# A change to a kernel

A Trainium2 kernel in raw Bass for eight cores. Each change is traced through the code before it is run; then its result is given, and at the end why.

## The inputs

From the reference program:

~~~python
kernel_name = 'mk_prb_d1_jaxref_2048_5848e3'
def setup_inputs(seed: int = 0):
    np.random.seed(seed)
    _w = jnp.asarray
    def _L0_attn_setup():
        import jax, jax.numpy as jnp
        import numpy as np
        HIDDEN = 2048
        NUM_HEADS = 16
        HEAD_DIM = HIDDEN // NUM_HEADS
        SCALE = HEAD_DIM ** (-0.5)
        key = jax.random.key(seed)
        ks = jax.random.split(key, 5)
        B, S = (2, 2048)
        init = HIDDEN ** (-0.5)
        return {'hidden_states': jax.random.normal(ks[0], (B, S, HIDDEN), dtype=jnp.float32), 'Wq': jax.random.normal(ks[1], (HIDDEN, HIDDEN), dtype=jnp.float32) * init, 'Wk': jax.random.normal(ks[2], (HIDDEN, HIDDEN), dtype=jnp.float32) * init, 'Wv': jax.random.normal(ks[3], (HIDDEN, HIDDEN), dtype=jnp.float32) * init, 'Wo': jax.random.normal(ks[4], (HIDDEN, HIDDEN), dtype=jnp.float32) * init}
    _L0_attn_in = _L0_attn_setup()
    def _L0_ffn_setup():
        import jax, jax.numpy as jnp
        import numpy as np
        B_, S, D = (4, 4096, 2048)
        OUT = 2048
        E, R = (8, 16)
        ALPHA = 32.0
        SCALING = ALPHA / R
        key = jax.random.key(seed)
        ks = jax.random.split(key, 6)
        x = jax.random.normal(ks[0], (B_, S, D), dtype=jnp.float32)
        W_base = jax.random.normal(ks[1], (OUT, D), dtype=jnp.float32) * D ** (-0.5)
        b_base = jax.random.normal(ks[2], (OUT,), dtype=jnp.float32) * 0.01
        router_W = jax.random.normal(ks[3], (E, D), dtype=jnp.float32) * D ** (-0.5)
        A = jax.random.normal(ks[4], (E, R, D), dtype=jnp.float32) * D ** (-0.5)
        Bw = jax.random.normal(ks[5], (E, OUT, R), dtype=jnp.float32) * 0.02
        return {'x': x, 'W_base': W_base, 'b_base': b_base, 'router_W': router_W, 'A': A, 'Bw': Bw}
    _L0_ffn_in = _L0_ffn_setup()
    _d = {
        "L0_attn_hidden_states": _L0_attn_in["hidden_states"],
        "L0_attn_Wq": _L0_attn_in["Wq"],
        "L0_attn_Wk": _L0_attn_in["Wk"],
        "L0_attn_Wv": _L0_attn_in["Wv"],
        "L0_attn_Wo": _L0_attn_in["Wo"],
        "L0_ffn_W_base": _L0_ffn_in["W_base"],
        "L0_ffn_b_base": _L0_ffn_in["b_base"],
        "L0_ffn_router_W": _L0_ffn_in["router_W"],
        "L0_ffn_A": _L0_ffn_in["A"],
        "L0_ffn_Bw": _L0_ffn_in["Bw"],
    }
    _x0 = _d["L0_attn_hidden_states"]
    _d["L0_attn_hidden_states"] = jax.random.normal(jax.random.fold_in(jax.random.key(seed), 1), (4, 2048, 2048), dtype=_x0.dtype)
    del _x0
    return _d
~~~

## The kernel

This version passes the check below.

~~~python
import numpy as np
import ml_dtypes
import concourse.bass as bass
import concourse.mybir as mybir
from contextlib import ExitStack
from concourse.bass_utils import run_bass_kernel_spmd
F32 = mybir.dt.float32
BF16 = mybir.dt.bfloat16
AF = mybir.ActivationFunctionType
ALU = mybir.AluOpType
AX = mybir.AxisListType
D = 2048
S = 2048
SO = 1024
H = 16
E = 8
R = 16
NC_ = 16
TW = 256
NX = S // TW
XT = NC_ * TW
NT = S // 128
ER = E * R
AW = ER + E
WC = NC_ * 128
SCALE = 128.0 ** -0.5
SHIFT = -24.0
EPS = 1e-5
LAG = 3
NP = 5
BY_ROW = (5, 6, 7)
PRO = (("V", 0), ("V", 1), ("V", 2), ("V", 3), ("K", 0), ("Q", 0), ("V", 4), ("V", 5), ("V", 6), ("V", 7), ("K", 1),
       ("Q", 1), ("V", 8), ("V", 9), ("V", 10), ("V", 11), ("K", 2), ("V", 12), ("V", 13), ("V", 14), ("K", 3),
       ("V", 15))
def pro_evicted(m):
    n = sum(kind == "V" for kind, _ in PRO[:m + 1])
    return n, m + 1 - n
def slot_units(h):
    if h < 15:
        units = [("K", s, 16) for s in range(4)] + [("Q", s, 16) for s in range(2)]
        if h < 12:
            units += [("V", 4 * (h % 4) + i, 16) for i in range(4)]
        return units
    return [("A", t, 4) for t in range(8)] + [("B", 0, 16), ("T", 0, 2), ("B", 1, 16)]
def ticks_after(h, t):
    total = sum(u[2] for u in slot_units(h))
    steps = 15 if 12 <= h < 15 else 16
    return min(total, -(-total * (t + 1) // steps))
def units_ending(h, t):
    out, at = [], 0
    before = ticks_after(h, t - 1) if t > 0 else 0
    for i, u in enumerate(slot_units(h)):
        at += u[2]
        if before < at <= ticks_after(h, t):
            out.append(i)
    return out
UNITS_BEFORE = [sum(10 if k < 12 else 6 for k in range(h)) for h in range(16)]
def turn(h, t):
    return 16 * h + t + max(h - 1, 0) + (1 if h >= 1 and t >= 2 else 0)
def sum_turn(h):
    return 16 * (h + 1) + 2 + h if h < 15 else turn(15, 15) + 1
def build():
    nc = bass.Bass("TRN2", target_bir_lowering=False)
    x_d = nc.dram_tensor("x", [NX, 128, NC_, TW], F32, kind="ExternalInput").ap()
    wq_d = nc.dram_tensor("wq", [H, 128, WC], F32, kind="ExternalInput").ap()
    wk_d = nc.dram_tensor("wk", [H, 128, WC], F32, kind="ExternalInput").ap()
    wv_d = nc.dram_tensor("wv", [4, 4, 128, WC], F32, kind="ExternalInput").ap()
    wo_d = nc.dram_tensor("wo", [NC_, 128, WC], F32, kind="ExternalInput").ap()
    wb_d = nc.dram_tensor("wb", [NC_, 128, WC], F32, kind="ExternalInput").ap()
    aw_d = nc.dram_tensor("aw", [128, NC_ * AW], F32, kind="ExternalInput").ap()
    bw_d = nc.dram_tensor("bw", [ER, D], F32, kind="ExternalInput").ap()
    bb_d = nc.dram_tensor("bb", [128, NC_], F32, kind="ExternalInput").ap()
    eye_d = nc.dram_tensor("eye", [128, 128], BF16, kind="ExternalInput").ap()
    xt_d = nc.dram_tensor("xt", [len(BY_ROW), 128, 2, D], F32, kind="ExternalInput").ap()
    y_d = nc.dram_tensor("y", [D, SO], F32, kind="ExternalOutput").ap()
    with ExitStack() as top:
        EC = top.enter_context
        def sb(name, shape, dt):
            return EC(nc.sbuf_tensor(name, shape, dt))
        xn_s = sb("xn_s", [128, NX * XT], BF16)
        attn_s = sb("attn_s", [128, H * SO], BF16)
        v_s = sb("v_s", [128, 2 * NT * 512], BF16)
        w_s = sb("w_s", [128, 8 * WC], BF16)
        k_s = sb("k_s", [128, 2 * S], BF16)
        q_s = sb("q_s", [128, 2 * SO], BF16)
        p_s = sb("p_s", [128, NP * SO], BF16)
        sum_s = sb("sum_s", [128, 2 * SO], BF16)
        rec_s = sb("rec_s", [128, SO], F32)
        aw_s = sb("aw_s", [128, NC_ * AW], BF16)
        bw_s = sb("bw_s", [ER, D], BF16)
        hm_s = sb("hm_s", [128, SO], BF16)
        ht_s = sb("ht_s", [128, SO], BF16)
        eye_s = sb("eye_s", [128, 128], BF16)
        mean_s = sb("mean_s", [128, 128], BF16)
        ones_s = sb("ones_s", [128, 128], BF16)
        comb_s = sb("comb_s", [128, 128], BF16)
        r_s = sb("r_s", [128, NT], F32)
        warm_s = sb("warm_s", [128, 1], F32)
        bn_s = sb("bn_s", [128, 2 * 4 * 6], F32)
        mv_s = sb("mv_s", [128, 2 * 2 * len(BY_ROW)], F32)
        lt_s = sb("lt_s", [128, 2], F32)
        ac_s = sb("ac_s", [128, 3], F32)
        dm_s = sb("dm_s", [128, TW], BF16)
        dr_s = sb("dr_s", [128, TW], BF16)
        bb_s = sb("bb_s", [128, NC_], F32)
        mx_s = sb("mx_s", [128, 8], F32)
        mk_s = sb("mk_s", [128, 8 * E], F32)
        c_s = sb("c_s", [128, 3], F32)
        sq_s = attn_s[:, 0:2 * XT]
        scr = attn_s[:, 2 * XT:2 * XT + 16 * TW]
        mp_s = scr[:, 0:2 * TW]
        sp_s = scr[:, 2 * TW:4 * TW]
        ln_s = scr[:, 4 * TW:6 * TW].bitcast(F32)
        mb_s = scr[:, 6 * TW:8 * TW]
        rb_s = scr[:, 8 * TW:16 * TW]
        xt_s = (attn_s[:, 12 * 1024:16 * 1024], attn_s[:, XT:2 * XT])
        stg_s = v_s[:, 0:NT * 512].bitcast(F32)
        P0 = EC(nc.psum_tensor("P0", [128, 1024], F32))
        P1 = EC(nc.psum_tensor("P1", [128, 1024], F32))
        PAV = EC(nc.psum_tensor("PAV", [128, 1024], F32))
        PPJ = EC(nc.psum_tensor("PPJ", [128, 1024], F32))
        PS = (P0, P1)
        def bank(b):
            return (P0, P1, PAV, PPJ)[b // 2][:, (b % 2) * 512:(b % 2 + 1) * 512]
        def sem(name):
            return EC(nc.semaphore(name))
        d_x = [sem(f"d_x{i}") for i in range(2 * NX)]
        d_xt = [sem(f"d_xt{i}") for i in range(len(BY_ROW))]
        d_x2 = [sem(f"d_x2{i}") for i in range(4)]
        d_w0 = [sem(f"d_w0{i}") for i in range(2)]
        d_wv = [sem(f"d_wv{i}") for i in range(4)]
        d_wk = [sem(f"d_wk{i}") for i in range(2)]
        d_wq = [sem(f"d_wq{i}") for i in range(2)]
        d_wo = [sem(f"d_wo{i}") for i in range(8)]
        d_xr = [sem(f"d_xr{i}") for i in range(4)]
        d_y = [sem(f"d_y{i}") for i in range(4)]
        d_aw, d_bw, d_bb, d_eye = (sem(n) for n in ("d_aw", "d_bw", "d_bb", "d_eye"))
        s_bn, s_mv, s_dm, s_dr, s_c2, a_lt, a_rt, a_ac, a_mv = (
            sem(n) for n in ("s_bn", "s_mv", "s_dm", "s_dr", "s_c2", "a_lt", "a_rt", "a_ac", "a_mv"))
        s_const, s_mp, s_mean, s_cen, s_sp, s_r, s_kq, s_xn, s_ev, s_rt, s_coll, s_norm, s_y = (
            sem(n) for n in ("s_const", "s_mp", "s_mean", "s_cen", "s_sp", "s_r", "s_kq", "s_xn", "s_ev", "s_rt",
                             "s_coll", "s_norm", "s_y"))
        a_warm, a_sq, a_ln, a_rstd, a_ev, a_turn, a_rec = (
            sem(n) for n in ("a_warm", "a_sq", "a_ln", "a_rstd", "a_ev", "a_turn", "a_rec"))
        t_m1, t_m2, t_s1, t_s2, t_r, t_pro, t_unit, t_sc, t_av, t_sum, t_base, t_y = (
            sem(n) for n in ("t_m1", "t_m2", "t_s1", "t_s2", "t_r", "t_pro", "t_unit", "t_sc", "t_av", "t_sum",
                             "t_base", "t_y"))
        xn4 = xn_s[:].rearrange("p (t c k) -> p t c k", c=NC_, k=TW)
        def xslice(c, s):
            return xn4[:, 2 * s:2 * s + 2, c, :]
        def xtok(c, t):
            o = (t // 2) * XT + c * TW + (t % 2) * 128
            return xn_s[:, o:o + 128]
        def two(ap):
            return ap.rearrange("p (a b) -> p a b", b=TW)
        def wslot(i):
            return w_s[:, i * WC:(i + 1) * WC]
        def wk(h, c):
            return wslot(4 + 2 * (h % 2))[:, c * 128:(c + 1) * 128]
        def wq(h, c):
            return wslot(5 + 2 * (h % 2))[:, c * 128:(c + 1) * 128]
        def wv(c):
            return w_s[:, c * 512:(c + 1) * 512]
        def kbuf(h):
            return k_s[:, (h % 2) * S:(h % 2 + 1) * S]
        def qbuf(h):
            return q_s[:, (h % 2) * SO:(h % 2 + 1) * SO]
        def vbuf(g, t):
            o = ((g % 2) * NT + t) * 512
            return v_s[:, o:o + 512]
        def pbuf(i):
            return p_s[:, (i % NP) * SO:(i % NP + 1) * SO]
        def sumbuf(h):
            return sum_s[:, (h % 2) * SO:(h % 2 + 1) * SO]
        def ybank(u):
            return bank(((6, 7), (0, 1), (2, 3), (4, 5))[u // 2 % 4][u % 2])
        def xres(u):
            return stg_s[:, (u % 4) * 512:(u % 4 + 1) * 512]
        def yout(u):
            return stg_s[:, (4 + u % 4) * 512:(5 + u % 4) * 512]
        block = EC(nc.Block())
        @block.sync
        def _(e):
            e.dma_start(out=eye_s[:], in_=eye_d).then_inc(d_eye, 16)
            e.dma_start(out=bb_s[:], in_=bb_d).then_inc(d_bb, 16)
            for u in range(32):
                j, s = u // 2, u % 2
                if u == 0:
                    e.wait_ge(t_av, 16 * 12)
                if u >= 4:
                    e.wait_ge(s_y, u - 3)
                e.dma_start(out=two(xres(u)), in_=x_d[2 * s:2 * s + 2, :, j, :].rearrange("t p k -> p t k")
                            ).then_inc(d_xr[u % 4], 16)
        @block.gpsimd
        def _(e):
            def load_x(i):
                for half in range(2):
                    o = i * XT + half * (XT // 2)
                    e.dma_start(out=xn_s[:, o:o + XT // 2].rearrange("p (c k) -> p c k", k=TW),
                                in_=x_d[i, :, half * 8:half * 8 + 8, :]).then_inc(d_x[2 * i + half], 16)
            def load_wv(g):
                for part in range(4):
                    e.dma_start(out=wslot(part), in_=wv_d[g, part]).then_inc(d_wv[part], 16)
            def load_wkq(h):
                e.dma_start(out=wslot(4 + 2 * (h % 2)), in_=wk_d[h]).then_inc(d_wk[h % 2], 16)
                e.dma_start(out=wslot(5 + 2 * (h % 2)), in_=wq_d[h]).then_inc(d_wq[h % 2], 16)
            def load_wo(n):
                src = (wb_d, wo_d)[n % 2][n // 2]
                e.dma_start(out=wslot(n % 8), in_=src).then_inc(d_wo[n % 8], 16)
            load_x(0)
            load_x(1)
            for k in range(2):
                e.dma_start(out=wslot(0)[:, k * 1024:(k + 1) * 1024], in_=wv_d[0, 0][:, k * 1024:(k + 1) * 1024]
                            ).then_inc(d_w0[k], 16)
            for part in range(1, 4):
                e.dma_start(out=wslot(part), in_=wv_d[0, part]).then_inc(d_wv[part], 16)
            load_wkq(0)
            for k in range(4):
                o = 2 * XT + k * (XT // 4)
                e.dma_start(out=xn_s[:, o:o + XT // 4].rearrange("p (c k) -> p c k", k=TW),
                            in_=x_d[2, :, 4 * k:4 * k + 4, :]).then_inc(d_x2[k], 16)
            load_x(3)
            load_x(4)
            for k, i in enumerate(BY_ROW):
                if k == 1:
                    e.wait_ge(t_s1, 4)
                if k == 2:
                    e.wait_ge(s_mv, 2)
                e.dma_start(out=xt_s[k % 2].rearrange("p (t w) -> p t w", w=D), in_=xt_d[k]).then_inc(d_xt[k], 16)
                load_x(i)
            load_wkq(1)
            e.dma_start(out=bw_s[:], in_=bw_d).then_inc(d_bw, 16)
            e.dma_start(out=aw_s[:], in_=aw_d).then_inc(d_aw, 16)
            e.wait_ge(t_pro, len(PRO))
            load_wv(1)
            for h in range(2, H):
                if h >= 3:
                    e.wait_ge(t_unit, UNITS_BEFORE[h - 3] + 6)
                if h == 15:
                    e.wait_ge(t_unit, UNITS_BEFORE[12])
                    for n in range(4):
                        load_wo(n)
                load_wkq(h)
                if h in (6, 10):
                    e.wait_ge(t_unit, UNITS_BEFORE[h - 2])
                    load_wv((h + 2) // 4)
            for n in range(4, 32):
                if n == 4:
                    e.wait_ge(t_unit, UNITS_BEFORE[14])
                if n == 6:
                    e.wait_ge(t_unit, UNITS_BEFORE[15])
                if n >= 8 and n % 2 == 0:
                    e.wait_ge(t_base, (n - 8) // 2 + 1)
                if n >= 8 and n % 2 == 1:
                    e.wait_ge(t_y, n - 7)
                load_wo(n)
        @block.vector
        def _(e):
            e.memset(mean_s[:], 1.0 / D)
            e.memset(ones_s[:], 1.0)
            e.memset(comb_s[:], 1.0 / 32)
            e.memset(c_s[:, 0:1], SHIFT)
            e.memset(c_s[:, 1:2], EPS)
            e.memset(c_s[:, 2:3], 0.0).then_inc(s_const, 1)
            def xchunks(i, half):
                o = i * XT + half * (XT // 2)
                return xn_s[:, o:o + XT // 2].rearrange("p (c k) -> p c k", k=TW)
            def rows(buf, i):
                return buf[:, i * TW:(i + 1) * TW].unsqueeze(1).to_broadcast([128, NC_ // 2, TW])
            def mean_parts(i):
                e.wait_ge(t_m1, i - 2)
                if i >= 4:
                    e.wait_ge(t_m2, i)
                e.tensor_copy(mp_s[:, 0:TW], bank(0)[:, 0:TW]).then_inc(s_mp, 1)
                e.wait_ge(s_mp, 2 * i - 5)
                e.tensor_sub(mp_s[:, TW:2 * TW], bank(0)[:, 0:TW], mp_s[:, 0:TW]).then_inc(s_mp, 1)
            def centre(i):
                e.wait_ge(t_m2, i + 1)
                if i >= 2:
                    e.wait_ge(s_cen, 2 * i - 2)
                e.tensor_copy(mb_s[:, (i % 2) * TW:(i % 2 + 1) * TW], bank(1)[:, 0:TW]).then_inc(s_mean, 1)
                e.wait_ge(s_mean, i + 1)
                if i == 2:
                    for k in range(4):
                        part = xn_s[:, 2 * XT + k * (XT // 4):2 * XT + (k + 1) * (XT // 4)].rearrange(
                            "p (c k) -> p c k", k=TW)
                        e.tensor_sub(part, part, mb_s[:, 0:TW].unsqueeze(1).to_broadcast([128, 4, TW])
                                     ).then_inc(s_cen if k % 2 else s_c2, 1)
                    return
                for half in range(2):
                    if i in BY_ROW:
                        e.wait_ge(d_x[2 * i + half], 16)
                    e.tensor_sub(xchunks(i, half), xchunks(i, half), rows(mb_s, i % 2)).then_inc(s_cen, 1)
            def square_parts(i):
                e.wait_ge(t_s1, i + 1)
                if i >= 1:
                    e.wait_ge(t_s2, i)
                e.tensor_copy(sp_s[:, 0:TW], bank(2)[:, 0:TW]).then_inc(s_sp, 1)
                e.wait_ge(s_sp, 2 * i + 1)
                e.tensor_sub(sp_s[:, TW:2 * TW], bank(2)[:, 0:TW], sp_s[:, 0:TW]).then_inc(s_sp, 1)
            def by_token(i):
                e.wait_ge(t_r, i + 1)
                e.tensor_copy(r_s[:, 2 * i:2 * i + 2], bank(3)[:, TW:TW + 2]).then_inc(s_r, 1)
            def row_moments(i, k):
                n = BY_ROW.index(i)
                if k == 0:
                    e.wait_ge(d_xt[n], 16)
                if n >= 1:
                    e.wait_ge(s_mv, 2 * n)
                for j in range(4):
                    e.bn_stats(out=bn_s[:, (4 * k + j) * 6:(4 * k + j + 1) * 6],
                               in_=xt_s[n % 2][:, k * D + j * 512:k * D + (j + 1) * 512]).then_inc(s_bn, 1)
                e.wait_ge(s_bn, 8 * n + 4 * k + 4)
                o = 2 * (2 * n + k)
                e.bn_aggr(out=mv_s[:, o:o + 2], in_=bn_s[:, 24 * k:24 * k + 24]).then_inc(s_mv, 1)
            def diagonals(i):
                n = BY_ROW.index(i)
                e.wait_ge(d_eye, 16)
                e.wait_ge(s_mv, 2 * n + 1 if i == 7 else 2 * n + 2)
                if i == 7:
                    e.wait_ge(a_mv, 1)
                if n >= 1:
                    e.wait_ge(t_s2, i)
                for k in range(2):
                    o = 2 * (2 * n + k)
                    e.tensor_scalar(dm_s[:, k * 128:(k + 1) * 128], eye_s[:], mv_s[:, o:o + 1], 1.0,
                                    ALU.mult, ALU.mult).then_inc(s_dm, 1)
                e.wait_ge(a_rt, n + 1)
                for k in range(2):
                    e.tensor_scalar(dr_s[:, k * 128:(k + 1) * 128], eye_s[:], r_s[:, 2 * i + k:2 * i + k + 1], 1.0,
                                    ALU.mult, ALU.mult).then_inc(s_dr, 1)
            def evict_kq(kind, s):
                m = PRO.index((kind, s))
                e.wait_ge(t_pro, m + 1)
                e.wait_ge(a_rstd, 2 * s + 2)
                dst = kbuf(0) if kind == "K" else qbuf(0)
                e.tensor_mul(dst[:, s * 512:(s + 1) * 512], bank(4 + m % 4), rb_s[:, s * 512:(s + 1) * 512]
                             ).then_inc(s_kq, 1)
            def scale(i):
                e.wait_ge(t_pro, (6, 6, 12, 12, 17, 17, 22, 22)[i])
                e.wait_ge(a_rstd, i + 1)
                if i not in BY_ROW:
                    e.wait_ge(a_sq, 2 * i + 2)
                e.wait_ge(s_cen, 2 * i + 2)
                for half in range(2):
                    e.tensor_mul(xchunks(i, half), xchunks(i, half), rows(rb_s, i)).then_inc(s_xn, 1)
            centre(0)
            centre(1)
            square_parts(0)
            square_parts(1)
            by_token(0)
            by_token(1)
            evict_kq("K", 0)
            evict_kq("Q", 0)
            centre(2)
            mean_parts(3)
            centre(3)
            square_parts(2)
            mean_parts(4)
            by_token(2)
            square_parts(3)
            centre(4)
            row_moments(5, 0)
            by_token(3)
            evict_kq("K", 1)
            square_parts(4)
            row_moments(5, 1)
            evict_kq("Q", 1)
            diagonals(5)
            centre(5)
            by_token(4)
            row_moments(6, 0)
            row_moments(6, 1)
            scale(0)
            diagonals(6)
            centre(6)
            evict_kq("K", 2)
            row_moments(7, 0)
            diagonals(7)
            centre(7)
            scale(1)
            evict_kq("K", 3)
            for i in range(2, NX):
                scale(i)
            def collapse(g):
                h, t = g // 16, g % 16
                e.wait_ge(a_turn, turn(h, t) + 1)
                if t == 0:
                    if h >= 2:
                        e.wait_ge(t_sum, h - 1)
                    e.tensor_copy(sumbuf(h), pbuf(g)).then_inc(s_coll, 1)
                else:
                    e.wait_ge(s_coll, g)
                    e.tensor_add(sumbuf(h), sumbuf(h), pbuf(g)).then_inc(s_coll, 1)
            def normalise(h):
                e.wait_ge(a_rec, h + 1)
                e.wait_ge(t_av, 16 * (h + 1))
                e.tensor_mul(attn_s[:, h * SO:(h + 1) * SO], PAV[:], rec_s[:]).then_inc(s_norm, 1)
            def evict(h, i):
                kind, idx, _ = slot_units(h)[i]
                n = UNITS_BEFORE[h] + (8 if kind == "T" else i)
                src = bank(7 if kind == "T" else 6 + n % 2)
                e.wait_ge(t_unit, n + 1)
                if kind == "K":
                    e.wait_ge(t_sc, 16 * h)
                    e.tensor_copy(kbuf(h + 1)[:, idx * 512:(idx + 1) * 512], src).then_inc(s_ev, 1)
                if kind == "Q":
                    e.wait_ge(t_sc, 16 * h)
                    e.tensor_copy(qbuf(h + 1)[:, idx * 512:(idx + 1) * 512], src).then_inc(s_ev, 1)
                if kind == "V":
                    g = h // 4 + 1
                    if g >= 2:
                        e.wait_ge(t_av, 64 * (g - 1))
                    e.tensor_copy(vbuf(g, idx), src).then_inc(s_ev, 1)
                if kind == "A":
                    mk = mk_s[:, idx * E:(idx + 1) * E]
                    e.reduce_max(mx_s[:, idx:idx + 1], src[:, ER:AW], axis=AX.X).then_inc(s_rt, 1)
                    e.wait_ge(s_rt, 2 * idx + 1)
                    e.tensor_scalar(mk, src[:, ER:AW], mx_s[:, idx:idx + 1], 2.0,
                                    ALU.is_equal, ALU.mult).then_inc(s_rt, 1)
                    e.wait_ge(s_rt, 2 * idx + 2)
                    e.tensor_mul(hm_s[:, idx * 128:(idx + 1) * 128].rearrange("p (a b) -> p a b", b=R),
                                 src[:, 0:ER].rearrange("p (a b) -> p a b", b=R),
                                 mk.unsqueeze(2).to_broadcast([128, E, R])).then_inc(s_ev, 1)
                if kind == "T":
                    e.tensor_copy(ht_s[:], src.bitcast(BF16)).then_inc(s_ev, 1)
            for h in range(H):
                for t in range(16):
                    if h + t > 0:
                        collapse(16 * h + t - 1)
                    for i in units_ending(h, t):
                        if slot_units(h)[i][0] != "B":
                            evict(h, i)
                    if h >= 1 and t == 2:
                        normalise(h - 1)
            collapse(255)
            normalise(15)
            e.wait_ge(d_bb, 16)
            for u in range(31):
                j = u // 2
                e.wait_ge(t_y, u + 1)
                e.wait_ge(d_xr[u % 4], 16 * (u // 4 + 1))
                if u >= 4:
                    e.wait_ge(d_y[u % 4], 16 * (u // 4))
                e.scalar_tensor_tensor(yout(u), ybank(u), bb_s[:, j:j + 1], xres(u),
                                       ALU.add, ALU.add).then_inc(s_y, 1)
            for half in range(2):
                part = slice(half * TW, (half + 1) * TW)
                e.wait_ge(t_y, 32 + half)
                if half == 0:
                    e.wait_ge(d_xr[3], 16 * 8)
                    e.wait_ge(d_y[3], 16 * 7)
                e.scalar_tensor_tensor(yout(31)[:, part], ybank(31 + half)[:, 0:TW], bb_s[:, 15:16],
                                       xres(31)[:, part], ALU.add, ALU.add).then_inc(s_y, 1)
        @block.scalar
        def _(e):
            e.wait_ge(s_const, 1)
            e.activation(warm_s[:], c_s[:, 2:3], AF.Exp, bias=c_s[:, 2:3]).then_inc(a_warm, 1)
            def square(i):
                for half in range(2):
                    e.wait_ge(s_cen, 2 * i + half + 1)
                    if i >= 2:
                        e.wait_ge(t_s1, i - 1)
                    o, q = i * XT + half * (XT // 2), (i % 2) * XT + half * (XT // 2)
                    e.activation(sq_s[:, q:q + XT // 2], xn_s[:, o:o + XT // 2], AF.Square,
                                 bias=c_s[:, 2:3]).then_inc(a_sq, 1)
            def rstd(i):
                e.wait_ge(t_s2, i + 1)
                if i >= 1:
                    e.wait_ge(a_rstd, i)
                e.activation(ln_s, bank(3)[:, 0:TW], AF.Ln, bias=c_s[:, 1:2]).then_inc(a_ln, 1)
                e.wait_ge(a_ln, i + 1)
                e.activation(rb_s[:, i * TW:(i + 1) * TW], ln_s, AF.Exp, bias=c_s[:, 2:3],
                             scale=-0.5).then_inc(a_rstd, 1)
            def last_row_moments():
                rows, o = xt_s[0][:, D:2 * D], 2 * (2 * 2 + 1)
                e.wait_ge(d_xt[2], 16)
                e.activation(rows, rows, AF.Copy, accum_out=ac_s[:, 0:1]).then_inc(a_ac, 1)
                e.wait_ge(a_ac, 1)
                e.activation(mv_s[:, o:o + 1], ac_s[:, 0:1], AF.Copy, scale=1.0 / D).then_inc(a_ac, 1)
                e.activation(ac_s[:, 1:2], ac_s[:, 0:1], AF.Copy, scale=-1.0 / D).then_inc(a_ac, 1)
                e.wait_ge(a_ac, 3)
                e.activation(rows, rows, AF.Square, bias=ac_s[:, 1:2], accum_out=ac_s[:, 2:3]).then_inc(a_ac, 1)
                e.wait_ge(a_ac, 4)
                e.activation(mv_s[:, o + 1:o + 2], ac_s[:, 2:3], AF.Copy, scale=1.0 / D).then_inc(a_mv, 1)
            def row_rstd(i):
                n = BY_ROW.index(i)
                e.wait_ge(s_mv, 2 * n + 1 if i == 7 else 2 * n + 2)
                if i == 7:
                    e.wait_ge(a_mv, 1)
                if n >= 1:
                    e.wait_ge(a_rt, n)
                e.activation(lt_s[:], mv_s[:, 4 * n:4 * n + 4].rearrange("p (k v) -> p k v", v=2)[:, :, 1], AF.Ln,
                             bias=c_s[:, 1:2]).then_inc(a_lt, 1)
                e.wait_ge(a_lt, n + 1)
                e.activation(r_s[:, 2 * i:2 * i + 2], lt_s[:], AF.Exp, bias=c_s[:, 2:3], scale=-0.5).then_inc(a_rt, 1)
            def spread_rstd(i):
                e.wait_ge(t_s2, i + 1)
                e.activation(rb_s[:, i * TW:(i + 1) * TW], bank(2)[:, 0:TW], AF.Copy).then_inc(a_rstd, 1)
            def evict_v(*tiles):
                for t in tiles:
                    m = PRO.index(("V", t))
                    e.wait_ge(t_pro, m + 1)
                    if t // 2 not in BY_ROW:
                        e.wait_ge(s_r, t // 2 + 1)
                    else:
                        e.wait_ge(a_rt, BY_ROW.index(t // 2) + 1)
                    e.activation(vbuf(0, t), bank(4 + m % 4), AF.Copy, scale=r_s[:, t:t + 1]).then_inc(a_ev, 1)
            square(0)
            square(1)
            rstd(0)
            rstd(1)
            evict_v(0, 1, 2, 3)
            square(2)
            square(3)
            rstd(2)
            evict_v(4, 5)
            rstd(3)
            square(4)
            evict_v(6, 7)
            row_rstd(5)
            rstd(4)
            spread_rstd(5)
            evict_v(8, 9, 10)
            row_rstd(6)
            evict_v(11)
            spread_rstd(6)
            last_row_moments()
            evict_v(12)
            row_rstd(7)
            spread_rstd(7)
            evict_v(13, 14, 15)
            def recip(h):
                e.wait_ge(t_sum, h + 1)
                if h >= 1:
                    e.wait_ge(s_norm, h)
                e.activation(rec_s[:], PS[sum_turn(h) % 2][:], AF.Ln, bias=c_s[:, 2:3]).then_inc(a_turn, 1)
                e.wait_ge(a_turn, sum_turn(h) + 1)
                e.activation(rec_s[:], rec_s[:], AF.Exp, bias=c_s[:, 2:3], scale=-1.0).then_inc(a_rec, 1)
            for h in range(H):
                for t in range(16):
                    g = 16 * h + t
                    e.wait_ge(t_sc, g + 1)
                    if g >= NP:
                        e.wait_ge(t_av, g - NP + 1)
                        e.wait_ge(s_coll, g - NP + 1)
                    e.activation(pbuf(g), PS[turn(h, t) % 2][:], AF.Exp, bias=c_s[:, 0:1],
                                 scale=SCALE).then_inc(a_turn, 1)
                    if h >= 1 and t == 1:
                        recip(h - 1)
            recip(15)
            for u in range(31):
                j, s = u // 2, u % 2
                e.wait_ge(s_y, u + 1)
                e.dma_start(out=y_d[j * 128:(j + 1) * 128, s * 512:(s + 1) * 512], in_=yout(u)
                            ).then_inc(d_y[u % 4], 16)
            for half in range(2):
                o = SO - 2 * TW + half * TW
                e.wait_ge(s_y, 32 + half)
                e.dma_start(out=y_d[15 * 128:16 * 128, o:o + TW], in_=yout(31)[:, half * TW:(half + 1) * TW]
                            ).then_inc(d_y[3], 16)
            for i in range(4):
                e.wait_ge(d_y[i], 16 * (9 if i == 3 else 8))
        @block.tensor
        def _(e):
            e.wait_ge(s_const, 1)
            def quarter(out, c):
                return out[32 * (c % 4):32 * (c % 4) + 32, 0:TW]
            def spin(n):
                for _ in range(n):
                    e.matmul(bank(7)[:, 0:128], lhsT=ones_s[:], rhs=ones_s[:], start=True, stop=True)
            def mean_whole(i):
                if i >= 1:
                    e.wait_ge(s_mean, i)
                for c in range(NC_):
                    if i == 1 and c == 8:
                        spin(20)
                    if i == 2 and c % 4 == 0:
                        e.wait_ge(d_x2[c // 4], 16)
                    if i < 2 and c % 8 == 0:
                        e.wait_ge(d_x[2 * i + c // 8], 16)
                    last = e.matmul(bank(1)[:, 0:TW], lhsT=mean_s[:], rhs=xn4[:, i, c, :],
                                    start=(c == 0), stop=(c == NC_ - 1))
                last.then_inc(t_m2, 1)
            def mean_parts(i):
                if i >= 4:
                    e.wait_ge(s_mp, 2)
                for c in range(NC_):
                    if c % 8 == 0:
                        e.wait_ge(d_x[2 * i + c // 8], 16)
                    last = e.matmul(quarter(bank(0), c), lhsT=mean_s[:, 0:32], rhs=xn4[:, i, c, :],
                                    start=(c < 4), stop=(c >= NC_ - 4), tile_position=(0, 32 * (c % 4)))
                last.then_inc(t_m1, 1)
            def mean(i):
                e.wait_ge(s_mean, i)
                for k in range(2):
                    e.wait_ge(s_mp, 2 * (i - 3) + k + 1)
                    last = e.matmul(bank(1)[:, 0:TW], lhsT=comb_s[:], rhs=mp_s[:, k * TW:(k + 1) * TW],
                                    start=(k == 0), stop=(k == 1))
                last.then_inc(t_m2, 1)
            def square_parts(i):
                if i >= 1:
                    e.wait_ge(s_sp, 2 * i)
                for c in range(NC_):
                    if c % 8 == 0:
                        e.wait_ge(a_sq, 2 * i + c // 8 + 1)
                    o = (i % 2) * XT + c * TW
                    last = e.matmul(quarter(bank(2), c), lhsT=mean_s[:, 0:32], rhs=sq_s[:, o:o + TW],
                                    start=(c < 4), stop=(c >= NC_ - 4), tile_position=(0, 32 * (c % 4)))
                last.then_inc(t_s1, 1)
            def variance(i):
                if i >= 1:
                    e.wait_ge(a_ln, i)
                    e.wait_ge(s_r, i)
                for k in range(2):
                    e.wait_ge(s_sp, 2 * i + k + 1)
                    last = e.matmul(bank(3)[:, 0:TW], lhsT=comb_s[:], rhs=sp_s[:, k * TW:(k + 1) * TW],
                                    start=(k == 0), stop=(k == 1))
                last.then_inc(t_s2, 1)
            def by_token(i):
                e.wait_ge(a_rstd, i + 1)
                for k in range(2):
                    o = i * TW + k * 128
                    last = e.matmul(bank(3)[:, TW + k:TW + k + 1], lhsT=rb_s[0:1, o:o + 128], rhs=ones_s[0:1, 0:1],
                                    start=True, stop=True)
                last.then_inc(t_r, 1)
            def spread(i):
                n = BY_ROW.index(i)
                e.wait_ge(s_mean, i)
                e.wait_ge(s_dm, 2 * n + 2)
                e.matmul(bank(1)[:, 0:TW], lhsT=ones_s[:], rhs=dm_s[:], start=True, stop=True).then_inc(t_m2, 1)
                if n == 0:
                    e.wait_ge(s_sp, 10)
                else:
                    e.wait_ge(a_rstd, i)
                e.wait_ge(s_dr, 2 * n + 2)
                e.matmul(bank(2)[:, 0:TW], lhsT=ones_s[:], rhs=dr_s[:], start=True, stop=True).then_inc(t_s2, 1)
            def pro_bank(m):
                if m >= 4:
                    v, kq = pro_evicted(m - 4)
                    if PRO[m - 4][0] == "V":
                        e.wait_ge(a_ev, v)
                    else:
                        e.wait_ge(s_kq, kq)
                return bank(4 + m % 4)
            def pro_v(t):
                out = pro_bank(PRO.index(("V", t)))
                for c in range(NC_):
                    if t in (4, 5) and c % 8 == 0:
                        e.wait_ge(s_c2, c // 8 + 1)
                    if t in (4, 5) and c % 8 == 4:
                        e.wait_ge(s_cen, 5 + c // 8)
                    if t not in (4, 5) and c % 8 == 0:
                        e.wait_ge(s_cen, 2 * (t // 2) + c // 8 + 1)
                    last = e.matmul(out, lhsT=xtok(c, t), rhs=wv(c), start=(c == 0), stop=(c == NC_ - 1))
                    if c == NC_ - 1:
                        last.then_inc(t_pro, 1)
                    if c == 7:
                        yield
            def pro_kq(kind, s):
                out = pro_bank(PRO.index((kind, s)))
                e.wait_ge(s_cen, 4 * s + 4)
                w = wk if kind == "K" else wq
                for c in range(NC_):
                    last = e.matmul(two(out), lhsT=w(0, c), rhs=xslice(c, s), start=(c == 0), stop=(c == NC_ - 1))
                    if c == NC_ - 1:
                        last.then_inc(t_pro, 1)
                    if c == 7:
                        yield
            def both(unit):
                for _ in unit:
                    pass
            mean_whole(0)
            mean_whole(1)
            outs = [pro_bank(t) for t in range(4)]
            for c in range(4):
                if c % 2 == 0:
                    e.wait_ge(d_w0[c // 2], 16)
                for t in range(2):
                    if c == 0:
                        e.wait_ge(s_cen, 1)
                    e.matmul(outs[t], lhsT=xtok(c, t), rhs=wv(c), start=(c == 0), stop=False)
            for part in range(4):
                if part >= 1:
                    e.wait_ge(d_wv[part], 16)
                for t in range(2 if part == 0 else 0, 4):
                    if part == 2 and t == 2:
                        by_token(0)
                    if part % 2 == 0:
                        e.wait_ge(s_cen, 2 * (t // 2) + part // 2 + 1)
                    for c in range(4 * part, 4 * part + 4):
                        last = e.matmul(outs[t], lhsT=xtok(c, t), rhs=wv(c), start=(c == 0), stop=(c == NC_ - 1))
                    if part == 3:
                        last.then_inc(t_pro, 1)
                if part == 0:
                    square_parts(0)
                if part == 1:
                    variance(0)
                    square_parts(1)
                if part == 2:
                    variance(1)
            e.wait_ge(d_wk[0], 16)
            both(pro_kq("K", 0))
            by_token(1)
            e.wait_ge(d_wq[0], 16)
            both(pro_kq("Q", 0))
            mean_whole(2)
            both(pro_v(4))
            mean_parts(3)
            unit = pro_v(5)
            next(unit)
            mean(3)
            both(unit)
            square_parts(2)
            unit = pro_v(6)
            next(unit)
            variance(2)
            both(unit)
            mean_parts(4)
            unit = pro_v(7)
            next(unit)
            by_token(2)
            square_parts(3)
            mean(4)
            both(unit)
            variance(3)
            both(pro_kq("K", 1))
            by_token(3)
            unit = pro_kq("Q", 1)
            next(unit)
            square_parts(4)
            both(unit)
            unit = pro_v(8)
            next(unit)
            variance(4)
            both(unit)
            spread(5)
            unit = pro_v(9)
            next(unit)
            by_token(4)
            both(unit)
            both(pro_v(10))
            both(pro_v(11))
            unit = pro_kq("K", 2)
            next(unit)
            spread(6)
            both(unit)
            both(pro_v(12))
            unit = pro_v(13)
            next(unit)
            spread(7)
            both(unit)
            both(pro_v(14))
            both(pro_kq("K", 3))
            both(pro_v(15))
            def base(j, s, out):
                n = 2 * j
                e.wait_ge(d_wo[n % 8], 16 * (n // 8 + 1))
                for c in range(NC_):
                    last = e.matmul(two(out), lhsT=wslot(n % 8)[:, c * 128:(c + 1) * 128], rhs=xslice(c, s),
                                    start=(c == 0), stop=False)
                    if c == NC_ - 1 and s == 1:
                        last.then_inc(t_base, 1)
                    yield
            def fill(h):
                for i, (kind, idx, _) in enumerate(slot_units(h)):
                    n = UNITS_BEFORE[h] + (8 if kind == "T" else i)
                    if kind == "B":
                        e.wait_ge(s_ev, UNITS_BEFORE[15] + 7 + 2 * idx)
                        yield from base(0, idx, ybank(idx))
                        continue
                    out = bank(7 if kind == "T" else 6 + n % 2)
                    if n < 2:
                        e.wait_ge(a_ev, pro_evicted(len(PRO) - 4 + n)[0])
                    else:
                        e.wait_ge(s_ev, n - 1)
                    if kind == "K":
                        if idx == 0:
                            e.wait_ge(d_wk[(h + 1) % 2], 16 * ((h + 1) // 2 + 1))
                        if h == 0:
                            e.wait_ge(s_xn, 4 * idx + 4)
                        for c in range(NC_):
                            last = e.matmul(two(out), lhsT=wk(h + 1, c), rhs=xslice(c, idx),
                                            start=(c == 0), stop=(c == NC_ - 1))
                            if c == NC_ - 1:
                                last.then_inc(t_unit, 1)
                            yield
                    if kind == "Q":
                        if idx == 0:
                            e.wait_ge(d_wq[(h + 1) % 2], 16 * ((h + 1) // 2 + 1))
                        for c in range(NC_):
                            last = e.matmul(two(out), lhsT=wq(h + 1, c), rhs=xslice(c, idx),
                                            start=(c == 0), stop=(c == NC_ - 1))
                            if c == NC_ - 1:
                                last.then_inc(t_unit, 1)
                            yield
                    if kind == "V":
                        if idx == 0:
                            for part in range(4):
                                e.wait_ge(d_wv[part], 16 * (h // 4 + (1 if part == 0 else 2)))
                        for c in range(NC_):
                            last = e.matmul(out, lhsT=xtok(c, idx), rhs=wv(c), start=(c == 0), stop=(c == NC_ - 1))
                            if c == NC_ - 1:
                                last.then_inc(t_unit, 1)
                            yield
                    if kind == "A":
                        if idx == 0:
                            e.wait_ge(d_aw, 16)
                        for c in range(NC_):
                            last = e.matmul(out[:, 0:AW], lhsT=xtok(c, idx), rhs=aw_s[:, c * AW:(c + 1) * AW],
                                            start=(c == 0), stop=(c == NC_ - 1))
                            if c == NC_ - 1:
                                last.then_inc(t_unit, 1)
                            if c % 4 == 3:
                                yield
                    if kind == "T":
                        e.wait_ge(d_eye, 16)
                        e.wait_ge(s_ev, UNITS_BEFORE[15] + 8)
                        for t in range(8):
                            last = e.transpose(out.bitcast(BF16)[:, t * 128:(t + 1) * 128],
                                               hm_s[:, t * 128:(t + 1) * 128], eye_s[:])
                            if t == 7:
                                last.then_inc(t_unit, 1)
                            if t % 4 == 3:
                                yield
            def scores(h, t):
                if t == 0:
                    if h == 0:
                        e.wait_ge(s_kq, 6)
                        e.wait_ge(s_mean, NX)
                    else:
                        e.wait_ge(s_ev, UNITS_BEFORE[h - 1] + 6)
                if turn(h, t) == 1:
                    e.wait_ge(s_r, 5)
                if turn(h, t) >= 2:
                    e.wait_ge(a_turn, turn(h, t) - 1)
                for s in range(2):
                    last = e.matmul(PS[turn(h, t) % 2][:, s * 512:(s + 1) * 512],
                                    lhsT=kbuf(h)[:, t * 128:(t + 1) * 128], rhs=qbuf(h)[:, s * 512:(s + 1) * 512],
                                    start=True, stop=True)
                last.then_inc(t_sc, 1)
            def weighted(g):
                h, t = g // 16, g % 16
                e.wait_ge(a_turn, turn(h, t) + 1)
                if t == 0:
                    if h == 0:
                        e.wait_ge(a_ev, NT)
                    else:
                        e.wait_ge(s_norm, h)
                        if h % 4 == 0:
                            e.wait_ge(s_ev, UNITS_BEFORE[h])
                for s in range(2):
                    last = e.matmul(PAV[:, s * 512:(s + 1) * 512],
                                    lhsT=vbuf(h // 4, t)[:, (h % 4) * 128:(h % 4 + 1) * 128],
                                    rhs=pbuf(g)[:, s * 512:(s + 1) * 512], start=(t == 0), stop=(t == 15))
                last.then_inc(t_av, 1)
            def row_sums(h):
                e.wait_ge(s_coll, 16 * (h + 1))
                e.wait_ge(a_turn, sum_turn(h) - 1)
                for s in range(2):
                    last = e.matmul(PS[sum_turn(h) % 2][:, s * 512:(s + 1) * 512], lhsT=ones_s[:],
                                    rhs=sumbuf(h)[:, s * 512:(s + 1) * 512], start=True, stop=True)
                last.then_inc(t_sum, 1)
            for h in range(H):
                work = fill(h)
                for t in range(16):
                    g = 16 * h + t
                    scores(h, t)
                    ticks = ticks_after(h, t) - (ticks_after(h, t - 1) if t > 0 else 0)
                    for k in range(ticks):
                        if h >= 1 and t == 1 and k == ticks // 2:
                            row_sums(h - 1)
                        next(work)
                    if g >= LAG:
                        weighted(g - LAG)
                for _ in work:
                    pass
            weighted(253)
            weighted(254)
            e.wait_ge(a_turn, turn(15, 15) + 1)
            for _ in base(1, 0, ybank(2)):
                pass
            weighted(255)
            row_sums(15)
            for _ in base(1, 1, ybank(3)):
                pass
            e.wait_ge(d_bw, 16)
            for u in range(31):
                j, s = u // 2, u % 2
                out = ybank(u)
                if u >= 4:
                    if u == 4:
                        e.wait_ge(a_turn, sum_turn(15) + 1)
                    if u >= 8:
                        e.wait_ge(s_y, u - 7)
                    for _ in base(j, s, out):
                        pass
                e.matmul(out, lhsT=bw_s[:, j * 128:(j + 1) * 128], rhs=ht_s[:, s * 512:(s + 1) * 512],
                         start=False, stop=False)
                n = 2 * j + 1
                e.wait_ge(d_wo[n % 8], 16 * (n // 8 + 1))
                for h in range(H):
                    if u == 0 and h == H - 1:
                        e.wait_ge(s_norm, H)
                    last = e.matmul(out, lhsT=wslot(n % 8)[:, h * 128:(h + 1) * 128],
                                    rhs=attn_s[:, h * SO + s * 512:h * SO + (s + 1) * 512],
                                    start=False, stop=(h == H - 1))
                last.then_inc(t_y, 1)
            for half in range(2):
                e.wait_ge(s_y, 24 + half)
                out = ybank(31 + half)[:, 0:TW]
                o = SO - 2 * TW + half * TW
                for c in range(NC_):
                    e.matmul(out, lhsT=wslot(30 % 8)[:, c * 128:(c + 1) * 128], rhs=xn4[:, 2 + half, c, :],
                             start=(c == 0), stop=False)
                e.matmul(out, lhsT=bw_s[:, 15 * 128:16 * 128], rhs=ht_s[:, o:o + TW], start=False, stop=False)
                for h in range(H):
                    last = e.matmul(out, lhsT=wslot(31 % 8)[:, h * 128:(h + 1) * 128],
                                    rhs=attn_s[:, h * SO + o:h * SO + o + TW], start=False, stop=(h == H - 1))
                last.then_inc(t_y, 1)
    return nc
def _heads(w):
    w = np.asarray(w, np.float32).reshape(NC_, 128, NC_, 128)
    return np.ascontiguousarray(w.transpose(0, 3, 2, 1)).reshape(NC_, 128, WC)
def kernel(L0_attn_hidden_states, L0_attn_Wq, L0_attn_Wk, L0_attn_Wv,
           L0_attn_Wo, L0_ffn_W_base, L0_ffn_b_base, L0_ffn_router_W,
           L0_ffn_A, L0_ffn_Bw):
    x = np.asarray(L0_attn_hidden_states, dtype=np.float32)
    B = x.shape[0]
    wv = np.asarray(L0_attn_Wv, np.float32).reshape(4, 512, 4, 4, 128)
    aw = np.concatenate([np.asarray(L0_ffn_A, np.float32).reshape(ER, D),
                         np.asarray(L0_ffn_router_W, np.float32)], axis=0)
    shared = {
        "wq": _heads(L0_attn_Wq),
        "wk": _heads(L0_attn_Wk),
        "wv": np.ascontiguousarray(wv.transpose(0, 2, 4, 3, 1)).reshape(4, 4, 128, WC),
        "wo": _heads(L0_attn_Wo),
        "wb": _heads(L0_ffn_W_base),
        "aw": np.ascontiguousarray(aw.reshape(AW, NC_, 128).transpose(2, 1, 0)).reshape(128, NC_ * AW),
        "bw": np.ascontiguousarray(np.asarray(L0_ffn_Bw, np.float32).transpose(0, 2, 1).reshape(ER, D)),
        "bb": np.ascontiguousarray(np.asarray(L0_ffn_b_base, np.float32).reshape(NC_, 128).T),
        "eye": np.eye(128, dtype=ml_dtypes.bfloat16),
    }
    in_maps = []
    for core in range(2 * B):
        b, g = divmod(core, 2)
        seq = np.roll(x[b], -g * SO, axis=0)
        m = dict(shared)
        m["xt"] = np.ascontiguousarray(np.stack([seq[i * TW:(i + 1) * TW].reshape(2, 128, D).transpose(1, 0, 2)
                                                 for i in BY_ROW]))
        m["x"] = np.ascontiguousarray(seq.reshape(NX, TW, NC_, 128).transpose(0, 3, 2, 1))
        in_maps.append(m)
    nc = build()
    res = run_bass_kernel_spmd(nc, in_maps, core_ids=list(range(2 * B)))
    out = np.empty((B, S, D), dtype=np.float32)
    for core in range(2 * B):
        b, g = divmod(core, 2)
        out[b, g * SO:(g + 1) * SO] = res.results[core]["y"].T
    return out
~~~

## The check

Each version is built for the chip and then run in the instruction-level simulator with its race detector on. The run must end, and the outputs must be finite and agree with the reference within bounds. A version can fail by a data race, a semaphore race, a deadlock, NaN or inf, wrong values, a read of memory that it has not written, or a refusal by the build. The simulator fills memory that was never written with NaN and refuses most reads of bytes that still belong to an earlier tile.

## Change 1, to the kernel above

~~~diff
--- before.py
+++ after.py
@@ -114,6 +114,7 @@
         mb_s = scr[:, 6 * TW:8 * TW]
         rb_s = scr[:, 8 * TW:16 * TW]
         xt_s = (attn_s[:, 12 * 1024:16 * 1024], attn_s[:, XT:2 * XT])
+        xf_s = attn_s[:, 12 * 1024:16 * 1024].bitcast(F32)
         stg_s = v_s[:, 0:NT * 512].bitcast(F32)
         P0 = EC(nc.psum_tensor("P0", [128, 1024], F32))
         P1 = EC(nc.psum_tensor("P1", [128, 1024], F32))
@@ -126,6 +127,7 @@
             return EC(nc.semaphore(name))
         d_x = [sem(f"d_x{i}") for i in range(2 * NX)]
         d_xt = [sem(f"d_xt{i}") for i in range(len(BY_ROW))]
+        d_xf = [sem(f"d_xf{i}") for i in range(2)]
         d_x2 = [sem(f"d_x2{i}") for i in range(4)]
         d_w0 = [sem(f"d_w0{i}") for i in range(2)]
         d_wv = [sem(f"d_wv{i}") for i in range(4)]
@@ -135,8 +137,8 @@
         d_xr = [sem(f"d_xr{i}") for i in range(4)]
         d_y = [sem(f"d_y{i}") for i in range(4)]
         d_aw, d_bw, d_bb, d_eye = (sem(n) for n in ("d_aw", "d_bw", "d_bb", "d_eye"))
-        s_bn, s_mv, s_dm, s_dr, s_c2, a_lt, a_rt, a_ac, a_mv = (
-            sem(n) for n in ("s_bn", "s_mv", "s_dm", "s_dr", "s_c2", "a_lt", "a_rt", "a_ac", "a_mv"))
+        s_bn, s_mv, s_dm, s_dr, s_c2, s_xf, a_xf, a_lt, a_rt, a_ac, a_mv = (
+            sem(n) for n in ("s_bn", "s_mv", "s_dm", "s_dr", "s_c2", "s_xf", "a_xf", "a_lt", "a_rt", "a_ac", "a_mv"))
         s_const, s_mp, s_mean, s_cen, s_sp, s_r, s_kq, s_xn, s_ev, s_rt, s_coll, s_norm, s_y = (
             sem(n) for n in ("s_const", "s_mp", "s_mean", "s_cen", "s_sp", "s_r", "s_kq", "s_xn", "s_ev", "s_rt",
                              "s_coll", "s_norm", "s_y"))
@@ -181,6 +183,8 @@
         block = EC(nc.Block())
         @block.sync
         def _(e):
+            e.dma_start(out=xf_s[:, 0:1024].rearrange("p (c k) -> p c k", k=TW), in_=x_d[0, :, 0:4, :]
+                        ).then_inc(d_xf[0], 16)
             e.dma_start(out=eye_s[:], in_=eye_d).then_inc(d_eye, 16)
             e.dma_start(out=bb_s[:], in_=bb_d).then_inc(d_bb, 16)
             for u in range(32):
@@ -207,7 +211,8 @@
             def load_wo(n):
                 src = (wb_d, wo_d)[n % 2][n // 2]
                 e.dma_start(out=wslot(n % 8), in_=src).then_inc(d_wo[n % 8], 16)
-            load_x(0)
+            e.dma_start(out=xn_s[:, XT // 2:XT].rearrange("p (c k) -> p c k", k=TW), in_=x_d[0, :, 8:16, :]
+                        ).then_inc(d_x[1], 16)
             load_x(1)
             for k in range(2):
                 e.dma_start(out=wslot(0)[:, k * 1024:(k + 1) * 1024], in_=wv_d[0, 0][:, k * 1024:(k + 1) * 1024]
@@ -344,6 +349,8 @@
                 e.wait_ge(s_cen, 2 * i + 2)
                 for half in range(2):
                     e.tensor_mul(xchunks(i, half), xchunks(i, half), rows(rb_s, i)).then_inc(s_xn, 1)
+            e.wait_ge(d_xf[0], 16)
+            e.tensor_copy(xn_s[:, 0:1024], xf_s[:, 0:1024]).then_inc(s_xf, 1)
             centre(0)
             centre(1)
             square_parts(0)
@@ -454,6 +461,8 @@
                                        xres(31)[:, part], ALU.add, ALU.add).then_inc(s_y, 1)
         @block.scalar
         def _(e):
+            e.dma_start(out=xf_s[:, 1024:2048].rearrange("p (c k) -> p c k", k=TW), in_=x_d[0, :, 4:8, :]
+                        ).then_inc(d_xf[1], 16)
             e.wait_ge(s_const, 1)
             e.activation(warm_s[:], c_s[:, 2:3], AF.Exp, bias=c_s[:, 2:3]).then_inc(a_warm, 1)
             def square(i):
@@ -506,6 +515,8 @@
                     else:
                         e.wait_ge(a_rt, BY_ROW.index(t // 2) + 1)
                     e.activation(vbuf(0, t), bank(4 + m % 4), AF.Copy, scale=r_s[:, t:t + 1]).then_inc(a_ev, 1)
+            e.wait_ge(d_xf[1], 16)
+            e.activation(xn_s[:, 1024:2048], xf_s[:, 1024:2048], AF.Copy).then_inc(a_xf, 1)
             square(0)
             square(1)
             rstd(0)
@@ -577,7 +588,11 @@
                         spin(20)
                     if i == 2 and c % 4 == 0:
                         e.wait_ge(d_x2[c // 4], 16)
-                    if i < 2 and c % 8 == 0:
+                    if i == 0 and c == 0:
+                        e.wait_ge(s_xf, 1)
+                    if i == 0 and c == 4:
+                        e.wait_ge(a_xf, 1)
+                    if i < 2 and c % 8 == 0 and i + c > 0:
                         e.wait_ge(d_x[2 * i + c // 8], 16)
                     last = e.matmul(bank(1)[:, 0:TW], lhsT=mean_s[:], rhs=xn4[:, i, c, :],
                                     start=(c == 0), stop=(c == NC_ - 1))
~~~

### Trace

1. The diff, hunk by hunk.
 - `xf_s` is a new F32 view of `attn_s[:, 12 * 1024:16 * 1024]`: 4096 bf16 columns, 2048 F32 columns.
 - New semaphores: `d_xf[0]`, `d_xf[1]`, `s_xf`, `a_xf`.
 - Sync queue: a first DMA moves `x_d[0, :, 0:4, :]` into `xf_s[:, 0:1024]`, raising `d_xf[0]`.
 - Gpsimd queue: `load_x(0)` becomes only its second half, `xn_s[:, XT // 2:XT]`, raising `d_x[1]`; `d_x[0]` is no longer raised.
 - Vector: before `centre(0)`, a wait on `d_xf[0]` and a copy into `xn_s[:, 0:1024]`, raising `s_xf`.
 - Scalar: a first DMA moves chunks 4 to 7 into `xf_s[:, 1024:2048]`, raising `d_xf[1]`; before `square(0)`, a wait and a Copy into `xn_s[:, 1024:2048]`, raising `a_xf`.
 - Tensor: `mean_whole(0)` waits on `s_xf` at c = 0 and `a_xf` at c = 4; the `d_x` wait now needs `i + c > 0`.

2. Shapes and operand legality. With TW = 256, four chunks are 1024 F32 columns, so `xf_s[:, 0:1024]` viewed as `p (c k)` is [128, 4, 256], matching `x_d[0, :, 0:4, :]`. Both sides of the new DMAs are F32. The Trainium skill's "DMA: Bandwidth & Descriptors" ties a casting DMA to GpSimd, but these two do not cast, so the sync and scalar queues may issue them. The cast to bf16 happens in `tensor_copy` and `activation`, both SBUF to SBUF. The view starts at byte 24576 of `attn_s`'s row, a multiple of four. These operands are legal.

3. Does any waiter still need the dropped `d_x[0]`? In `mean_whole`, i = 0 gives: c = 0 waits `s_xf` ≥ 1, and `i + c` = 0 skips `d_x[0]`; c = 4 waits `a_xf` ≥ 1; c = 8 waits `d_x[1]` ≥ 16, which the rewritten gpsimd DMA raises. At i = 1, c = 0 waits `d_x[2]` and c = 8 waits `d_x[3]`, both raised by `load_x(1)`. `mean_parts(3)` and `mean_parts(4)` wait on `d_x[6]` to `d_x[9]`. `centre` waits on `d_x` only for i in (5, 6, 7). No waiter on `d_x[0]` remains, so no hang arises there.

4. Are the bytes of `xn_s[:, 0:4096]` written before they are read? Columns 0 to 1023 come from Vector, 1024 to 2047 from Scalar, and 2048 to 4095 from the gpsimd DMA. The c = 0..3 matmuls follow `s_xf`, c = 4..7 follow `a_xf`, and c = 8..15 follow `d_x[1]`. `centre(0)` rewrites the block in place after `e.wait_ge(t_m2, 1)`. That increment rides on the c = 15 matmul, behind all three waits, so Vector's read of Scalar's columns and of its own earlier copy is ordered through the tensor engine. `square(0)` waits on `s_cen`, and so comes later. This chain closes.

5. Do the new waits form a cycle? The sync DMA has nothing before it, and the scalar DMA precedes `e.wait_ge(s_const, 1)`. Vector raises `s_const` from its memsets before it waits on `d_xf[0]`. Scalar's warm activation then runs, and its `d_xf[1]` wait depends only on its own DMA. No cycle. Each new semaphore has one increment and one threshold, so the waits have a single meaning. The file's semaphores now sum to 55 for the DMAs, 11, 13, 7 and 12, or 98.

6. Who else uses the bytes of `xf_s`? The other views of `attn_s` are `sq_s` = columns 0 to 8191, `scr` = 8192 to 12287 (with `rb_s` the last part, 10240 to 12287), and `xt_s[1]` = 4096 to 8191. None of these touches 12288 upward. But `xt_s = (attn_s[:, 12 * 1024:16 * 1024], ...)` has as its element 0 exactly columns 12288 to 16383, the same bytes as `xf_s`. Its writers and readers decide the matter.

7. Is the first write of `xt_s[0]` ordered after the use of `xf_s`? On the gpsimd queue, in order: the half load of tile 0, `load_x(1)`, two parts of `wslot(0)`, three more weight parts, `load_wkq(0)`, four parts of tile 2, `load_x(3)`, `load_x(4)`, then the loop over `BY_ROW`.
 - At k = 0, neither `if k == 1` nor `if k == 2` applies, so `e.dma_start(out=xt_s[k % 2]..., in_=xt_d[k])` is issued with no wait at all.
 - No `wait_ge` stands earlier in the gpsimd program either. The k = 1 wait, `t_s1` ≥ 4, and the k = 2 wait, `s_mv` ≥ 2, come after this DMA.
 - In the code before the change that was enough: nothing had used these columns by then.
 - Now the sync DMA and the scalar DMA write the same columns, while Vector reads the first half and Scalar the second half in their conversion copies.

8. Might the long list of loads ahead of it order the `xt_d[0]` DMA? The skill's DMA page states that DMAs from different issuing engines run on the same 16 engines and interleave, and that even two DMAs on one queue are not ordered; only a completion semaphore orders them. The gpsimd program waits on neither `d_xf`, `s_xf` nor `a_xf`, nor on anything downstream such as `t_m2`. So the write of `xt_d[0]` is unordered against the two staging writes (write after write) and against the two copies out (write after read). The bulk queued in front makes a late arrival likely in time, but it is not an order that a detector accepts.

9. Could readers downstream repair it? `row_moments(5, 0)` waits on `d_xt[0]`, which covers gpsimd's DMA but not the staging. Vector's own `tensor_copy` stands earlier in that program, but that says nothing about when the DMA write began. At k = 2 `xt_s[0]` is reused after `s_mv` ≥ 2, which is far past the staging. The k = 0 write alone is exposed.

10. Weighing. The dataflow of tile 0, the `d_x` bookkeeping, the semaphores and the operand types all hold. The fault is the aliasing of `xf_s` with `xt_s[0]` without any wait on the gpsimd side. It is present on every schedule as an unordered pair. The values would probably survive, because the loads ahead are long, so wrong values rank behind it. The forecast is that the race detector reports two unordered accesses to `attn_s` columns 12288 to 16383.

Verdict before the run: it fails with a data race (chance of passing: 4 in 100).

### Result

The version failed with a data race.

~~~text
RaceCondition: Single-core race (core 0)
WRITE(attn_s) without proper synchronization with prior op READ(attn_s) which is DVE instruction #7, but this WRITE is only synchronized with DVE instructions through #0. The current op is SDMA packets on SWDGE queue 0 (qPoolDynamic) engines 0,1,2,3,4,5,6,7,8,9,10,11,12,13,14,15 (#18 on engine 0).
Prior Instruction I-269 : DVE TensorCopy out=[dt.bfloat16@xn_s_set:[[32768, 128], [1, 1024]]] in=[dt.float32@attn_s_set+6144:[[8192, 128], [1, 1024]]]  update:S[s_xf]++1
Current Instruction I-130 :  PL DMACopy out=[dt.bfloat16@attn_s_set+12288:[[16384, 128], [1, 4096]]] in=[dt.float32@xt_set:[[4096, 128], [1, 4096]]] queue=qPoolDynamic mode=Copy oob_is_err=True cce_op=AluOpType.bypass single_packet=False ant_dge_precooked=False  update:S[d_xt0]+=16
~~~

## Trying a fix

Steps 7 and 8 found this: the message's `I-130` is the unwaited k = 0 load raising `d_xt0`, and `I-269` is Vector's copy raising `s_xf`, at F32 offset 6144, bf16 column 12288. The load must wait for both staging copies, Scalar's `a_xf` included.

~~~diff
--- before.py
+++ after.py
@@ -228,4 +228,7 @@
             load_x(4)
             for k, i in enumerate(BY_ROW):
+                if k == 0:
+                    e.wait_ge(s_xf, 1)
+                    e.wait_ge(a_xf, 1)
                 if k == 1:
                     e.wait_ge(t_s1, 4)
~~~

`s_xf` and `a_xf` each follow the full `d_xf` count and complete with the copy out, so the two waits order the load after both staging writes and both reads. Neither copy needs anything from the gpsimd queue, so no cycle arises, and no semaphore is added. What remains is a second fault behind the first, such as in the conversion of tile 0; step 4's chain, which holds, makes that unlikely. Chance of passing: 94 in 100.

The patched version passed the check.

The run confirms that the two waits close the reported race and that none hid behind it; the patched version was not run on a chip. The patch cures the fault and keeps the whole change. It gives up an overlap: the k = 0 load and the two DMAs of `load_x(5)` behind it are now issued only after both copies. From k = 1 on, the wait on `t_s1` ≥ 4 ensured that already. One wait on `t_m2` ≥ 1 there, which follows both copies, would likely serve too; it was not run.

## Why change 1 failed

The reported pair is Vector's read in its staging copy and the k = 0 load's write of the same bytes. The Trainium skill's "Trainium Architecture — The Big Picture" gives the rule that decides the case: each engine has its own instruction stream, and the streams synchronize only through semaphores. The gpsimd queue therefore had to wait, directly or through a later semaphore, for both staging copies before it issued the load. The same wait covers the two staging DMA writes, since each copy follows its own `d_xf` count. Before the change the k = 0 load needed no wait, because the bytes had no earlier user.

On a chip an early landing would put `xt` data into tile 0. Eighteen gpsimd DMAs stand ahead, so it may seldom show (not run), but no rule prevents it.

The trace in hindsight. Step 7 decided it: the k = 0 DMA into `xt_s[0]` "is issued with no wait at all".

Step 8 is too wide in "The gpsimd program waits on neither `d_xf`, `s_xf` nor `a_xf`, nor on anything downstream such as `t_m2`". That program does wait downstream, first on `t_s1` ≥ 4 at k = 1, as step 7 says; the true fact is that no such wait precedes the k = 0 DMA.

Step 6's list of the other views is incomplete. `normalise(12)` to `normalise(15)` also write columns 12288 upward through `attn_s` directly, and the output matmuls read them. These uses come after the staging copies through the prologue's waits, so the verdict does not change.

Step 10's "The values would probably survive" is a guess that the result leaves open. The semaphore sum of 98 recounts correctly. The pass of the patched version bears out steps 3 to 5 in the simulator.

To carry over. When a new staging view aliases an existing buffer, find the next write to those bytes through any view, by a DMA or by an engine. Check that it is ordered, directly or through other semaphores, after every write and read through the new view. A write that was safe as the first use of the bytes loses that safety.
